# A change to a kernel

A Trainium2 kernel in raw Bass. Each change is traced through the code before it is run; then its result is given, and at the end why.

## The inputs

The reference program's inputs, by name, type and shape:

~~~text
L0_attn_x: float32 [8, 512, 128]
L0_attn_Wq: float32 [128, 1024]
L0_attn_Wk: float32 [128, 1024]
L0_attn_Wv: float32 [128, 1024]
L0_attn_pre_proj: float32 [16, 16]
L0_attn_post_proj: float32 [16, 16]
L0_attn_mem_k: float32 [16, 16, 64]
L0_attn_mem_v: float32 [16, 16, 64]
L0_attn_Wo: float32 [1024, 128]
L0_attn_bo: float32 [128]
L0_ffn_W1: float32 [8, 128, 256]
L0_ffn_b1: float32 [8, 256]
L0_ffn_W3: float32 [8, 128, 256]
L0_ffn_b3: float32 [8, 256]
L0_ffn_W2: float32 [8, 256, 128]
L0_ffn_b2: float32 [8, 128]
L0_ffn_Wg: float32 [128, 8]
L0_ffn_bg: float32 [8]
L0_ffn_Wf: float32 [128, 128]
L0_ffn_bf: float32 [128]
L1_attn_norm_w: float32 [128]
L1_attn_norm_b: float32 [128]
L1_attn_qkv_w: float32 [384, 128]
L1_attn_qkv_b: float32 [384]
L1_attn_proj_w: float32 [128, 128]
L1_attn_proj_b: float32 [128]
L1_ffn_Wr: float32 [128, 8]
L1_ffn_W1: float32 [8, 128, 512]
L1_ffn_b1: float32 [8, 512]
L1_ffn_W2: float32 [8, 512, 128]
L1_ffn_b2: float32 [8, 128]
~~~

## The kernel

This version passes the check below. Parts that the changes do not touch are left out, as marked.

~~~python
import itertools
from contextlib import ExitStack
import numpy as np
import concourse.bass as bass
from concourse import mybir
F32 = mybir.dt.float32
F32R = mybir.dt.float32r
U32 = mybir.dt.uint32
BF16 = mybir.dt.bfloat16
ALU = mybir.AluOpType
ACT = mybir.ActivationFunctionType
AX = mybir.AxisListType
P = 128
B, T, C = 8, 512, 128
NT = T // P
H, DH, NM = 16, 64, 16
HC = H * DH // P
NIT = H // 2
E0, HID0 = 8, 256
E1, HID1 = 8, 512
HM1 = HID1 // P
CAP = int(T / E1 * 1.25)
# ... lines 23 to 30 left out
KEYS = NM + T
UNITS = 2 * NT
# ... lines 33 to 35 left out
GROUPS0 = TILES0 // NT
DUOS0 = TILES0 // 2
CUTS0 = B * T // P
KEEP_AT = (0, 144, 416, 816, 1344)
TURN_AT = (0, 128, 384, 768, 1280)
# ... lines 41 to 43 left out
    def __init__(self, sem, per_row, preset=0):
        self.sem, self.per_row, self.preset = sem, per_row, preset
    def at(self, b, n):
        return b * self.per_row + (n + self.preset)
def build(nc, x, Wq, Wk, Wv, pre, post, mem_k, mem_v, Wo, bo, W1, b1, W3, b3, W2, b2, Wg, bg, Wf, bf,
          norm_w, norm_b, qkv_w, qkv_b, proj_w, proj_b, Wr, V1, c1, V2, c2, out, x0_slots, y0_slots, x_slots, y_slots):
    with ExitStack() as ctx:
# ... lines 51 to 54 left out
        def sem(name):
            return ctx.enter_context(nc.semaphore(name))
        sc = ps("sc", [P, 5, 512])
        tr = ps("tr", [P, 512])
# ... lines 59 to 78 left out
        before = sb("before", [P, P], BF16)
# ... lines 80 to 89 left out
        x1_all = arena[:, 0:4096].rearrange("p (b n) -> p b n", b=B)
# ... lines 91 to 103 left out
        h1 = sb("h1", [P, 2, T])
        hu = sb("hu", [P, 2, T])
        ht = sb("ht", [P, 2, T])
        hh = sb("hh", [P, 2, T])
# ... lines 108 to 117 left out
        xnT = sb("xnT", [P, T])
# ... lines 119 to 123 left out
        tile_e = sb("tile_e", [1, TILES0], mybir.dt.int32)
        x_hl = sb("x_hl", [P, 2, T], F32R)
# ... lines 126 to 134 left out
        attn = sb("attn", [P, TURN_AT[-1]])
        attnT = sb("attnT", [P, TURN_AT[-1]])
        attn_mem = sb("attn_mem", [P, NT, H, NM])
        memT = sb("memT", [P, T])
        y0_pick = sb("y0_pick", [P, 2, NT, C])
        sg = sb("sg", [P, NT, C])
        xn1T = sb("xn1T", [P, T])
# ... lines 142 to 149 left out
        at = sb("at", [P, 4, PICKS])
# ... lines 151 to 159 left out
        v1 = [a[:, i, :] for a in (h1, hu, ht, hh) for i in range(2)]
        k_flat = k_hl[:, :, :, :].rearrange("p a k n -> p (a k n)")
        xT_hl = [[k_flat[:, (2 * i + j) * HALF:(2 * i + j + 1) * HALF] for j in range(2)] for i in range(2)]
        y0_flat = y0_pick[:, :, :, :].rearrange("p k t c -> p (k t c)")
        wv_flat = wv[:, :, :, :].rearrange("p t k c -> p (t k c)")
        lg0 = wv_flat[:, 0:256].rearrange("p (b e) -> p b e", e=E0)
        pr0 = wv_flat[:, 256:512].rearrange("p (b e) -> p b e", e=E0)
        rank0 = wv_flat[:, 512:768].rearrange("p (b e) -> p b e", e=E0)
        slot0 = wv_flat[:, 768:1024].rearrange("p (b e) -> p b e", e=E0)
        cmp0 = [fb[:, 4096 + 1024 * i:4096 + 1024 * (i + 1)].rearrange("p (b i j) -> p b i j", i=E0, j=E0) for i in range(2)]
        chosen0 = sb("chosen0", [P, BLOCKS, E0], BF16)
        ids0 = fb[:, 6144:6656].rearrange("p (i b) -> p i b", b=2 * BLOCKS)
        pk0 = fb[:, 6656:6912].rearrange("p (b e) -> p b e", e=E0)
        pm0 = fb[:, 6912:7168].rearrange("p (b e) -> p b e", e=E0)
        cuts = y0_pick[:, 0, 0, 0:CUTS0]
        over = y0_pick[:, 1, 0:2, :].rearrange("p t c -> p (t c)").rearrange("p (e n) -> p e n", e=E0)
        tiles_e = sb("tiles_e", [P, 3, E0])
        tri_e = sb("tri_e", [P, E0, E0])
# ... lines 178 to 184 stand in the diff
        hh0 = [hh[:, i, :] for i in range(2)]
        hh0T = [attnT[:, i * T:(i + 1) * T] for i in range(2)]
        y0_sb = [wv_flat[:, i * T:(i + 1) * T] for i in range(2)]
        raw13 = v1
        xn0T = [xnT[:, :], facc[:, :, :].rearrange("p t c -> p (t c)")]
        hid = [[h1[:, :, :].rearrange("p a n -> p (a n)")[:, HALF * m:HALF * (m + 1)] for m in range(3)]
               + [hu[:, :, :].rearrange("p a n -> p (a n)")[:, 0:HALF]],
               [hu[:, :, :].rearrange("p a n -> p (a n)")[:, HALF * m:HALF * (m + 1)] for m in (1, 2)]
               + [ht[:, :, :].rearrange("p a n -> p (a n)")[:, HALF * m:HALF * (m + 1)] for m in (0, 1)]]
        y_sb = [wv_flat[:, 384 * i:384 * (i + 1)].rearrange("p (s c) -> p s c", c=C) for i in range(2)]
        hn = [xn, fb[:, 5888:6400].rearrange("p (t c) -> p t c", t=NT)]
        n_flat = n_all[:, :, :, :].rearrange("p a k c -> p (a k c)")
        mt_flat = mt_all[:, :, :, :].rearrange("p a k c -> p (a k c)")
        hnT = [n_flat[:, 1024 + T * i:1024 + T * (i + 1)] for i in range(2)]
        qk = [mt_flat[:, 1024 * i:1024 * (i + 1)].rearrange("p (t k c) -> p t k c", t=NT, k=2) for i in range(2)]
        vT = [n_flat[:, T * i:T * (i + 1)] for i in range(2)]
        aT = [attnT[:, T * i:T * (i + 1)] for i in range(2)]
        cw = sb("cw", [P, 2, C])
# ... lines 203 to 207 left out
        z = [fb[:, 6400:6912], attn[:, 0:T]]
        zt = [attn[:, T:2 * T], memT[:, :]]
# ... lines 210 to 219 left out
        spare = [attn[:, 0:T], attn[:, T:2 * T], attnT[:, 0:T], attnT[:, T:2 * T], flat(xn), flat(xn1)] + [
# ... lines 221 to 233 left out
        x1_in = sem("x1_in")
# ... lines 235 to 244 left out
        su_act = sem("su_act")
        su_done = sem("su_done")
        def sig(name, per_row, preset=0):
            return Signal(sem(name), per_row, preset)
        def sig0(name, preset=0):
            return Signal(sem(name), 0, preset)
        var0_ready = sem("var0_ready")
        rstd0_ready = sem("rstd0_ready")
        xn0_ready = sem("xn0_ready")
        xn0T_ps = sem("xn0T_ps")
        xn0T_ready = sem("xn0T_ready")
        logit0_ps = sem("logit0_ps")
        logit0_ready = sem("logit0_ready")
        gexp0_done = sem("gexp0_done")
        chosen0_ready = sem("chosen0_ready")
        pos0_ps = sem("pos0_ps")
        routed0 = sem("routed0")
        w13_split = sem("w13_split")
# ... lines 263 to 269 stand in the diff
        up0_ps = sem("up0_ps")
        hb0_ready = sem("hb0_ready")
        hu0_ready = sem("hu0_ready")
        th0_ready = sem("th0_ready")
        hh0_ready = sem("hh0_ready")
        hh0T_ps = sem("hh0T_ps")
        hh0T_ready = sem("hh0T_ready")
        y0_ps = sem("y0_ps")
        y0_copied = sem("y0_copied")
        y0_ready = sem("y0_ready")
        y0_stored = [sem("y0_stored0"), sem("y0_stored1")]
        mt_split = sem("mt_split")
        cast_done = sem("cast_done")
        g_split = sem("g_split")
        mem_kept = sig("mem_kept", NIT * UNITS, 4)
        g_ready = [sig("g0_ready", NIT), sig("g1_ready", NIT)]
        key_high = sig("key_high", NIT * 2)
        misc_ready = sig("misc_ready", NIT * 4)
# ... lines 288 to 295 left out
        tr_ready = sig("tr_ready", NIT * UNITS, 4)
# ... lines 297 to 375 left out
        def sum_of(r):
            return flat(xn1) if r == 0 else y0_pick[:, 0, :, :].rearrange("p t c -> p (t c)")
# ... lines 378 to 389 left out
        STAGES = ("turn", "cwT", "qk0", "apply", "qk1", "proj", "v", "cw")
# ... lines 391 to 397 left out
        def c_left(i):
            name, r = stage(i)
            return {"turn": (hT_ready.sem, r + 1), "cwT": (cwT_ready.sem, r + 1), "apply": (aT_ready.sem, r + 1),
# ... lines 401 to 413 left out
        def _(sp):
# ... lines 415 to 442 left out
            sp.dma_start(x0_slots.rearrange("(p r) c -> p (r c)", p=P).rearrange("p (k n) -> p k n", n=T),
                         flat(sg).unsqueeze(1).to_broadcast([P, SLOTS0 * C // P // T, T])).then_inc(slots0_cleared, 16)
            sp.wait_ge(chunk_read, FOLDS * HC)
            sp.wait_ge(su_pe, R_COPIED)
            for a, half in enumerate((h1, hu, ht, hh)):
                for i, w in enumerate((W1, W3)):
# ... lines 449 to 452 left out
            small = [(wf, Wf), (b2T, b2), (bf_b[:, :], row(bf).partition_broadcast(P)), (qkv_raw, qkv_w), (projT[:, :], proj_w),
                     (norm_w_col, column(norm_w)), (norm_b_col, column(norm_b)),
                     (qk_bias[:, :, :].rearrange("p a c -> p (a c)"), row(qkv_b[0:2 * C]).partition_broadcast(P)),
                     (v_bias[:, :], column(qkv_b[2 * C:3 * C])), (pb_b[:, :], row(proj_b).partition_broadcast(P)),
                     (wr[:, :], Wr), (c1c[:, :, :], c1)]
            small += [(w2T[i].rearrange("p e m h -> p e (m h)"), W2[:, 4 * i:4 * i + 4, :]) for i in range(2)]
            assert len(small) == N_S
            for dst, src in small:
                sp.dma_start(dst, src).then_inc(loaded_s, 16)
            for i, b_ in enumerate((b1, b3)):
                sp.dma_start(b13_b[:, :, i * HID0:(i + 1) * HID0],
                             b_.rearrange("(a e) n -> a e n", a=1).to_broadcast([P, E0, HID0])).then_inc(biases_in, 16)
            sp.dma_start(x_slots.rearrange("(p r) c -> p (r c)", p=P).rearrange("p (k n) -> p k n", n=T),
                         flat(sg).unsqueeze(1).to_broadcast([P, SLOTS * C // P // T, T])).then_inc(slots_cleared, 16)
            sp.wait_ge(scattered0, 16 * SCATTERS0)
            def store_y0(q):
                sp.wait_ge(y0_ready, q + 1)
# ... lines 470 to 488 stand in the diff
                sp.dma_start(xn_all[:, bass.ds(b - 1, 1), :].rearrange("p o n -> p (o n)"), flat(xn1)
                             ).then_inc(xn1_kept.sem, 16)
            def next_xn(b):
                sp.wait_ge(xnT_ps.sem, xnT_ps.at(b, 1))
                sp.dma_start(flat(xn), xn_all[:, bass.ds(b + 1, 1), :].rearrange("p o n -> p (o n)")
                             ).then_inc(xn_loaded.sem, 16)
            next_xn(1)
            sp.dma_start(c2_b.rearrange("p e c -> p (e c)"),
                         c2.rearrange("e c -> (e c)").rearrange("(a n) -> a n", a=1).partition_broadcast(P)
                         ).then_inc(v_in, 16)
            for e in range(E1):
                sp.dma_start(v1[e], V1[e]).then_inc(v_in, 16)
                sp.dma_start(v2[:, e, :, :], V2[e].rearrange("(m p) c -> p m c", p=P)).then_inc(v_in, 16)
            keep_xn1(1)
            for b in range(2, B - 1):
                next_xn(b)
                keep_xn1(b)
# ... lines 506 to 529 left out
            for r in range(B):
                sp.wait_ge(out_ready.sem, r + 1)
                sp.dma_start(out[r].rearrange("(t p) c -> p t c", p=P), x1_all[:, r, :].rearrange("p (t c) -> p t c", t=NT)
# ... lines 533 to 535 left out
        def _(pool):
# ... lines 537 to 564 left out
            pool.drain()
            pool.memset(ones_row[:, :], 1.0).then_inc(consts, 1)
            for i in range(2):
                half = slice(16 * i, 16 * i + 16)
                pool.wait_ge(var0_ready, i + 1)
                pool.tensor_tensor(rstd[:, half], veps[:, half], neghalf[:, half], ALU.pow).then_inc(rstd0_ready, 1)
            pool.wait_ge(loaded_n, 16 * N_N)
            for c in range(HC):
                ins = pool.tensor_tensor(
                    mem_scaled[c // 4][:, c % 4, :].rearrange("p (h m) -> p h m", h=H),
                    mem_vT[:, c, :].unsqueeze(1).to_broadcast([P, H, NM]),
                    post_col[:, c, :].unsqueeze(2).to_broadcast([P, H, NM]), ALU.mult)
            ins.then_inc(mem_scaled_ready, 1)
            pool.wait_ge(routed0, 1)
            pool.wait_ge(slots0_cleared, 16)
            def scatter0(i):
                r, n = divmod(i, PICKS)
                pool.indirect_dma_start(
# ... lines 583 to 591 stand in the diff
            casts = itertools.count(1)
            def split(dst, src):
                n = next(casts)
                pool.tensor_copy(dst[0], src).then_inc(cast_done, 1)
                pool.wait_ge(cast_done, n)
                return pool.tensor_tensor(dst[1], src, dst[0], ALU.subtract)
            def split_m(it, k):
                split([mt_hl[:, it, k, w, :] for w in range(2)], mt_all[:, it, k, :]).then_inc(mt_split, 1)
            def split_v1(e):
                split([v1_hl(e, w) for w in range(2)], v1[e]).then_inc(v1_split.sem, 1)
            def next_g(it, k):
                pool.tensor_copy(k_hl[:, :, k, 0:NM], g_hl[:, it % NIT, k, :, :]).then_inc(g_ready[k].sem, 1)
            def picks(b):
                def each(a):
                    return a.unsqueeze(1).to_broadcast([P, 2, NT, E1])
                def as_picks(i):
                    return picked[:, i, :, :].rearrange("p (k t) e -> p k t e", k=2)
                pool.wait_ge(pos_ready.sem, pos_ready.at(b - 1, 1))
# ... lines 610 to 662 left out
            def normalise(b, n, u):
                t = u % NT
                src, dst = keep_slot(kept, u), turn_slot(attn, u)
                it, head = divmod(u, UNITS)
                pool.wait_ge(rden_ready.sem, rden_ready.at(b, n))
                pool.wait_ge(tr_ready.sem, tr_ready.at(b, n - 4))
# ... lines 669 to 679 left out
            def row(b):
# ... lines 681 to 683 left out
                def gather0(n):
                    pool.indirect_dma_start(
                        out=y0_pick[:, n // NT, n % NT, :], out_offset=None, in_=y0_slots,
# ... lines 687 to 691 left out
                for it in range(NIT):
                    for u in range(UNITS):
# ... lines 694 to 709 left out
                        if u == 0:
                            pool.wait_ge(sc_ready.sem, sc_ready.at(b, it * UNITS))
                            pool.nop(nofuse=True)
                            next_g(it, 1)
                        if u == 4 and not (b in (0, B - 1) and it == NIT - 1):
                            pool.wait_ge(sc_ready.sem, sc_ready.at(b, it * UNITS + 4))
                            pool.nop(nofuse=True)
                            next_g(it + 1, 0)
# ... lines 718 to 728 left out
                        if tail and (it, u) == ROOT1_AT.get(b, (3, 1)):
                            root1(b)
                        if tail and (it, u) in PICKS_AT.get(b, ((5, 5), (5, 6), (5, 7), (6, 0), (6, 1))):
                            next(routing)
                        if tail and (it, u) in scatters_at:
                            scatter(scatters_at.index((it, u)))
            for i in range(SCATTERS0_AHEAD):
                scatter0(i)
            pool.wait_ge(g_split, 1)
            next_g(0, 0)
            row(0)
            normalise(1, 0, -1)
            for d in range(DUOS0):
                q = d // 2
                pool.wait_ge(hb0_ready, d + 1)
                if d >= 2:
                    pool.wait_ge(hh0_ready, d - 1)
                pool.tensor_tensor(hu0[d % 2].rearrange("p (j n) -> p j n", j=2), hb0[d % 2][:, :, 0:HID0],
# ... lines 747 to 758 stand in the diff
            pool.wait_ge(slots_cleared, 16)
            for b in range(1, B):
                row(b)
            normalise(B, 0, -1)
            root(B)
            root1(B)
            for _ in picks(B):
                pass
            for n in range(PICKS):
                scatter(n)
            for r in range(B):
                if r % (B // 2) == 0:
                    for half in range(2):
                        pool.wait_ge(y_stored[half], 32 * (E1 // 2) * (r // (B // 2) + 1))
                if r >= 3:
                    pool.wait_ge(z_ready.sem, r - 2)
                for n in range(PICKS):
                    pool.indirect_dma_start(
# ... lines 777 to 781 left out
        def _(act):
# ... lines 783 to 797 left out
            for r in range(B):
# ... lines 799 to 801 left out
                act.activation(xn0T[r % 2], (tr, sa)[r % 2][:, :], ACT.Copy).then_inc(xn0T_ready, 1)
# ... lines 803 to 838 left out
            def high0(q):
                act.wait_ge(xg0_turned, q + 1)
                if q >= 2:
                    act.wait_ge(up0_ps, 2 * (q - 1))
                act.activation(x0T_hl[q % 2][0], tr[:, :], ACT.Copy).then_inc(x0T_high, 1)
# ... lines 844 to 848 left out
            def turned0(d):
# ... lines 850 to 852 left out
                act.activation(hh0T[d % 2], sa[:, :], ACT.Copy).then_inc(hh0T_ready, 1)
            def y0_out(q):
# ... lines 855 to 857 left out
                act.activation(y0_sb[q % 2], mbs[q % 2], ACT.Copy).then_inc(y0_copied, 1)
# ... lines 859 to 861 left out
            def x_turned(b):
                act.wait_ge(xnT_ps.sem, xnT_ps.at(b, 1))
                act.activation(xnT[:, :], tr[:, :], ACT.Copy).then_inc(xnT_ready.sem, 1)
            def x_highs(b):
                act.wait_ge(xnT_ready.sem, xnT_ready.at(b, 1))
                act.wait_ge(sc_ready.sem, sc_ready.at(b, 0))
                act.activation(x_hl[:, 0, :], xnT[:, :], ACT.Copy).then_inc(x_high.sem, 1)
# ... lines 869 to 875 left out
            def turned(b, n, u):
                t = u % NT
                act.wait_ge(tr_ready.sem, tr_ready.at(b, n))
                act.wait_ge(av_done.sem, av_done.at(b, n - 4))
                act.activation(turn_slot(attnT, u), tr[:, 0:P * (t + 1)], ACT.Copy).then_inc(attnT_ready.sem, 1)
            def mem_turned(b, g):
                act.wait_ge(memT_ps.sem, memT_ps.at(b, g + 1))
                act.activation(memT[:, :], tr[:, :], ACT.Copy).then_inc(memT_ready.sem, 1)
            def row_tail(b):
# ... lines 885 to 890 left out
                act.activation(xn1T[:, :], tr[:, :], ACT.Copy).then_inc(xn1T_ready.sem, 1)
                yield
                act.wait_ge(logit_ps.sem, logit_ps.at(b - 1, 1))
                act.activation(lg1[:, :, :], tr[:, 0:NT * E1].rearrange("p (t e) -> p t e", t=NT), ACT.Copy
# ... lines 895 to 900 left out
                act.activation(pos[:, :, :].rearrange("p t e -> p (t e)"), tr[:, 0:NT * E1], ACT.Copy
# ... lines 902 to 908 left out
            def row(b, rest=None):
# ... lines 910 to 917 left out
                for it in range(NIT):
                    for u in range(UNITS):
# ... lines 920 to 925 left out
                        if it == NIT - 1 and u == 7 and not last:
                            x_highs(b + 1)
# ... lines 928 to 936 left out
                        if it == NIT - 1 and u == 5 and not last:
                            x_turned(b + 1)
# ... lines 939 to 948 left out
            x_turned(0)
            x_highs(0)
            evict(7)
            row(0)
            rest = row_tail(1)
            for u in (-3, -2, -1):
                turned(1, u + 1, u)
            next(rest)
            copied(w2f[:, 0:2, :, :].rearrange("p e m c -> p (e m c)"), mb[:, :], 4, scale=0.5)
            copied(w2f[:, 2:4, :, :].rearrange("p e m c -> p (e m c)"), bank(2), 5, scale=0.5)
            next(rest)
            copied(w2f[:, 4:6, :, :].rearrange("p e m c -> p (e m c)"), bank(3), 6, scale=0.5)
            high0(0)
            copied(w2f[:, 6:8, :, :].rearrange("p e m c -> p (e m c)"), bank(4), 7, scale=0.5)
            for q in range(2):
                copied(b2f_b[:, 4 * q:4 * q + 4, :].rearrange("p e c -> p (e c)"), bank(q), 8 + q)
            for d in range(DUOS0 + 3):
                if d % 2 == 0 and d // 2 + 1 < GROUPS0:
                    high0(d // 2 + 1)
                if 1 <= d <= DUOS0:
# ... lines 969 to 978 stand in the diff
            for u in (-3, -2, -1):
                turned(B, u + 1, u)
            def high(n):
                act.wait_ge(xg_turned.sem, n + 1)
                act.activation(xT_hl[n % 2][0], tr[:, 0:HALF], ACT.Copy).then_inc(xT_ready.sem, 1)
            def relu(n, m):
                act.wait_ge(up_ps.sem, HM1 * n + m + 1)
                if n >= 2:
                    act.wait_ge(down_ps.sem, n - 1)
                act.activation(hid[n % 2][m], bank(m)[:, 0:HALF], ACT.Relu, bias=c1c[:, n % E1, m:m + 1]
                               ).then_inc(up_act.sem, 1)
            def evacuate_c(i):
                name, r = stage(i)
                if name == "turn":
                    act.wait_ge(hT_ps.sem, r + 1)
                    act.activation(hnT[r % 2], c_bank(i), ACT.Copy).then_inc(hT_ready.sem, 1)
                if name == "v":
                    act.wait_ge(v_ps.sem, r + 1)
                    act.activation(vT[r % 2], c_bank(i), ACT.Identity, bias=v_bias[:, 0:1]).then_inc(vT_ready.sem, 1)
                if name == "cw":
                    act.wait_ge(cmax_ready.sem, r + 1)
                    act.activation(cw[:, r % 2, :], c_bank(i)[:, 0:C], ACT.Exp, bias=cmax[:, r % 2:r % 2 + 1],
                                   scale=float(1.0 / np.sqrt(T))).then_inc(cexp_done.sem, 1)
# ... lines 1002 to 1043 left out
        def _(dve):
            for s in (mem_kept, kept_ready, attn_ready, tr_ready, attnT_ready, av_done):
# ... lines 1046 to 1148 left out
            dve.tensor_copy(tile_e[:, :], tile_f)
# ... lines 1150 to 1156 left out
                ins = dve.tensor_copy(take0[:, :, k * NT:(k + 1) * NT], by_block(1, k).rearrange("p (b t) -> p b t", t=NT))
            ins.then_inc(routed0, 1)
            dve.wait_ge(loaded_n, 16 * N_N)
            dve.tensor_reduce(same_slot, ident[:, :].rearrange("p (h m) -> p m h", m=NM), AX.X, ALU.add)
            dve.drain()
            for g in range(2):
                ins = dve.scalar_tensor_tensor(out=pre_mix[:, g, :, :], in0=pre_row[:, g, :].unsqueeze(2).to_broadcast([P, H, NM]),
                                               scalar=float(DH) ** -0.5,
                                               in1=same_slot.unsqueeze(1).to_broadcast([P, H, NM]), op0=ALU.mult, op1=ALU.mult)
            ins.then_inc(mix_ready, 1)
            scale_chunks(4)
            dve.wait_ge(su_act, G_COPIED)
            dve.tensor_tensor(g_hl[:, :, :, 1, :], bank(3)[:, 0:H * NM].rearrange("p (a k m) -> p a k m", a=NIT, k=2),
                              g_hl[:, :, :, 0, :], ALU.subtract).then_inc(g_split, 1)
            scale_chunks(6)
            def low13(e):
                dve.wait_ge(w13_high, e + 1)
                dve.tensor_tensor(w13_hl[:, e, 1, :], raw13[e], w13_hl[:, e, 0, :], ALU.subtract).then_inc(w13_split, 1)
# ... lines 1175 to 1186 stand in the diff
            def silu0(d):
                dve.wait_ge(th0_ready, d + 1)
                dve.scalar_tensor_tensor(out=hh0[d % 2], in0=hh0[d % 2], scalar=1.0, in1=hu0[d % 2],
                                         op0=ALU.add, op1=ALU.mult).then_inc(hh0_ready, 1)
            def x_lows(b):
                dve.wait_ge(x_high.sem, x_high.at(b, 1))
                dve.tensor_tensor(x_hl[:, 1, :], xnT[:, :], x_hl[:, 0, :], ALU.subtract).then_inc(x_low.sem, 1)
            def keys_low(b, it, k):
                dve.wait_ge(key_high.sem, key_high.at(b, 2 * it + k + 1))
                dve.nop(nofuse=True)
                dve.tensor_tensor(k_hl[:, 1, k, NM:KEYS], mb[:, :], k_hl[:, 0, k, NM:KEYS], ALU.subtract
                                  ).then_inc(misc_free.sem, 1)
            def top(b, n, u):
                t = u % NT
                src, w = score_slot(u)
                dve.wait_ge(sc_ready.sem, sc_ready.at(b, n))
                dve.nop(nofuse=True)
                dve.max(top8[:, t, :], src).then_inc(top_done.sem, 1)
# ... lines 1205 to 1217 left out
            def row_gate(b):
                dve.wait_ge(y0_taken.sem, y0_taken.at(b, 16 * PICKS))
                for t in range(NT):
                    dve.scalar_tensor_tensor(out=facc[:, t, :], in0=y0_pick[:, 0, t, :], scalar=p0_pick[:, bass.ds(b, 1), t],
# ... lines 1222 to 1224 left out
                for t in range(NT):
                    ins = dve.scalar_tensor_tensor(out=facc[:, t, :], in0=y0_pick[:, 1, t, :],
# ... lines 1227 to 1234 left out
            def row_tail(b):
# ... lines 1236 to 1241 left out
                x1 = x1_all[:, bass.ds(r, 1), :].rearrange("p o n -> p (o n)")
# ... lines 1243 to 1246 left out
                for t in range(NT):
                    dve.bn_stats(stats[:, t, :], x1_all[:, bass.ds(r, 1), t * C:(t + 1) * C].rearrange("p o n -> p (o n)"))
# ... lines 1249 to 1259 left out
                for t in range(NT):
                    ins = dve.tensor_scalar(xn1[:, t, :], x1_all[:, bass.ds(r, 1), t * C:(t + 1) * C].rearrange("p o n -> p (o n)"),
# ... lines 1262 to 1331 left out
                            keep(b, v, v - 1)
                        if b == 0 and u == 6:
                            low13(it)
                        if b == 1 and (it, u) in GATE_AT0:
                            next(gating0)
                        if b and (it, u) in GATE_AT:
                            next(gating)
                        if (it, u) in tail_at:
                            next(rest)
            x_lows(0)
            row(0)
            keep(1, 0, -1)
            dve.wait_ge(su_pe, SU_BIASES)
            dve.tensor_tensor(qk_bias[:, :, :].rearrange("p a c -> p (a c)"), sa[:, 0:2 * C],
                              qk_bias[:, :, :].rearrange("p a c -> p (a c)"), ALU.add)
            dve.tensor_tensor(v_bias[:, :], sa[:, 2 * C:2 * C + 1], v_bias[:, :], ALU.add)
            dve.tensor_scalar(qkvT[:, :, :].rearrange("p a c -> p (a c)"), qkv_raw, norm_w_col, None, ALU.mult
# ... lines 1349 to 1358 stand in the diff
                    low0(d // 2 + 1)
            dve.wait_ge(x1_in, 16 * B)
            x_lows(1)
            for b in range(1, B):
                row(b)
            keep(B, 0, -1)
            def low(n):
                dve.wait_ge(xT_ready.sem, n + 1)
                dve.tensor_tensor(xT_hl[n % 2][1], tr[:, 0:HALF], xT_hl[n % 2][0], ALU.subtract).then_inc(xT_low.sem, 1)
            def relu(n, m):
                dve.wait_ge(up_ps.sem, HM1 * n + m + 1)
                if n >= 2:
                    dve.wait_ge(down_ps.sem, n - 1)
                dve.tensor_scalar(hid[n % 2][m], bank(m)[:, 0:HALF], c1c[:, n % E1, m:m + 1], 0.0, ALU.add, ALU.max
                                  ).then_inc(up_dve.sem, 1)
            def y_of(n):
                dve.wait_ge(down_ps.sem, n + 1)
# ... lines 1376 to 1409 left out
            def gate(r):
                s1, x1 = xn_all[:, r, :], x1_all[:, r, :]
# ... lines 1412 to 1419 left out
            def evacuate_c(i):
# ... lines 1421 to 1438 left out
                if name == "cw":
# ... lines 1440 to 1442 left out
                    dve.tensor_scalar(cmax[:, r % 2:r % 2 + 1], cmax[:, r % 2:r % 2 + 1], float(-1.0 / np.sqrt(T)), None,
# ... lines 1444 to 1488 left out
        def _(pe):
# ... lines 1490 to 1497 left out
            def turn(dst, src):
                for t in range(NT):
                    ins = pe.transpose(dst[:, t * P:(t + 1) * P], src[:, t * C:(t + 1) * C], ident[:, :])
                return ins
            pe.wait_ge(consts, 1)
            pe.wait_ge(loaded_v, 16 * N_V)
            for r in range(B + 1):
                if r < B:
# ... lines 1506 to 1508 left out
                    turn((tr, sa)[r % 2], xn_all[:, r, :]).then_inc(xn0T_ps, 1)
# ... lines 1510 to 1546 left out
            for g in range(2):
                for c in range(HC):
                    ins = pe.matmul(mb[:, g * C:(g + 1) * C], mem_scaled[c // 4][:, c % 4, g * P:(g + 1) * P],
                                    wo_sb[:, c, :], start=(c == 0), stop=(c == HC - 1))
            ins.then_inc(su_pe, 1)
            fold(6)
            def w2_fold(q, dst):
                for j in range(4):
                    ins = pe.matmul(dst[:, j * C:(j + 1) * C], w2T[q // 2][:, 2 * (q % 2) + j // 2, j % 2, :], wf,
                                    start=True, stop=True)
                ins.then_inc(su_pe, 1)
            def b2_fold(q, dst):
                for j in range(4):
                    ins = pe.matmul(dst[:, j * C:(j + 1) * C], b2T[:, 4 * q + j:4 * q + j + 1].to_broadcast([P, P]), wf,
                                    start=True, stop=True)
                ins.then_inc(su_pe, 1)
            def biases_fold(dst):
                pe.matmul(dst[:, 0:2 * C], norm_b_col.to_broadcast([P, P]), qkv_raw[:, 0:2 * C], start=True, stop=True)
                pe.matmul(dst[:, 2 * C:2 * C + 1], qkv_raw[:, 2 * C:3 * C], norm_b_col, start=True, stop=True
                          ).then_inc(su_pe, 1)
            def turned0(q):
                pe.wait_ge(xg0_loaded[q % 2], 16 * (q // 2 + 1))
# ... lines 1569 to 1588 stand in the diff
                    pe.wait_ge(hh0T_ready, d)
                turn(sa, hh0[d % 2]).then_inc(hh0T_ps, 1)
            def down0(d):
                q = d // 2
                pe.wait_ge(hh0T_ready, d + 1)
                if d % 2 == 0 and q >= 2:
                    pe.wait_ge(y0_copied, q - 1)
                for j in range(2):
                    i = 2 * d + j
                    e = tile_of[i]
                    for m in range(2):
                        ins = pe.matmul(mbs[q % 2][:, (i % NT) * C:(i % NT + 1) * C],
                                        hh0T[d % 2][:, (2 * j + m) * P:(2 * j + m + 1) * P],
                                        w2f[:, bass.ds(e, 1), m, :].rearrange("p o c -> p (o c)"),
                                        start=(m == 0), stop=(m == 1))
                ins.then_inc(y0_ps, 1)
            def scores(b, n, u):
                t = u % NT
# ... lines 1607 to 1613 left out
                for lo, hi in ((0, cut), (cut, w)):
                    if lo == hi:
                        continue
                    for i, (a, m) in enumerate(PARTS):
# ... lines 1618 to 1621 left out
            def turned(b, n, u, tr_left=None):
# ... lines 1623 to 1625 left out
                src = turn_slot(attn, u)
                for j in range(t + 1):
                    ins = pe.transpose(tr[:, j * P:(j + 1) * P], src[:, j * P:(j + 1) * P], ident[:, :])
                ins.then_inc(tr_ready.sem, 1)
            def attend(b, n, u):
                t = u % NT
                k = u % UNITS // NT
                if t == 0:
                    pe.wait_ge(*misc_left(b, u // UNITS, f"values{k}"))
                pe.wait_ge(attnT_ready.sem, attnT_ready.at(b, n))
                src = turn_slot(attnT, u)
                for j in range(t + 1):
                    ins = pe.matmul(sa[:, t * C:(t + 1) * C], src[:, j * P:(j + 1) * P], wv[:, j, k, :],
                                    start=False, stop=False, skip_group_check=True)
                ins.then_inc(av_done.sem, 1)
            def misc(b, it, name, guard, pieces):
                pe.wait_ge(*guard)
                for at, width, lhsT, rhs, start, stop in pieces:
                    ins = pe.matmul(mb[:, at:at + width], lhsT, rhs, start=start, stop=stop)
# ... lines 1645 to 1651 stand in the diff
                return misc(b, it, f"keys{k}", guard, [(0, T, mt_hl[:, it, k, w, :], x_hl[:, m, :], i == 0, i == 2)
                                                       for i, (w, m) in enumerate(PARTS)])
            def values(b, it, k, guard):
                return misc(b, it, f"values{k}", guard, [(t * C, C, xnT[:, t * P:(t + 1) * P], n_all[:, it, k, :], True, True)
                                                         for t in range(NT)])
            def x_turned(b, guard):
                if guard is not None:
                    pe.wait_ge(*guard)
                if b:
                    pe.wait_ge(xn_loaded.sem, xn_loaded.at(b - 1, 16))
                    pe.nop(nofuse=True)
                turn(tr, flat(xn) if b else xn_all[:, 0, :]).then_inc(xnT_ps.sem, 1)
                return xnT_ready.sem, xnT_ready.at(b, 1)
            def mem_turned(b, g, guard):
                pe.wait_ge(*guard)
                pe.wait_ge(mem_kept.sem, mem_kept.at(b, NIT * UNITS * (g + 1) // 2))
                for t in range(NT):
                    ins = pe.transpose(tr[:, t * P:(t + 1) * P],
# ... lines 1670 to 1678 left out
            def xn1_turned(b, guard):
# ... lines 1680 to 1682 left out
                turn(tr, flat(xn1)).then_inc(xn1T_ps.sem, 1)
                return xn1T_ready.sem, xn1T_ready.at(b - 1, 1)
            def logits(b, guard):
                pe.wait_ge(*guard)
                pe.wait_ge(xn1T_ready.sem, xn1T_ready.at(b - 1, 1))
                for t in range(NT):
                    ins = pe.matmul(tr[:, t * E1:(t + 1) * E1], xn1T[:, t * P:(t + 1) * P], wr[:, :], start=True, stop=True)
                ins.then_inc(logit_ps.sem, 1)
                return lg1_read.sem, lg1_read.at(b - 1, 1)
            def positions(b, guard):
                pe.wait_ge(*guard)
                pe.wait_ge(chosen_ready.sem, chosen_ready.at(b - 1, 1))
                for t in range(NT):
                    for s in range(t + 1):
                        ins = pe.matmul(tr[:, t * E1:(t + 1) * E1], before[:, :] if s == t else ones_h[:, :],
                                        chosen[:, s, :], start=(s == 0), stop=(s == t))
                ins.then_inc(pos_ps.sem, 1)
                return pos_ready.sem, pos_ready.at(b - 1, 1)
            ROUTE_AT = ((2, 2), (3, 2), (5, 2))
            ROUTE_AT1 = ((3, 2), (3, 6), (6, 2))
            def row(b):
                tail, last = b > 1, b in (0, B - 1)
                route_at = (ROUTE_AT if tail else ROUTE_AT1) if b else (None,) * 3
                guard = (misc_free.sem, misc_free.at(b, 0)) if tail else (xnT_ready.sem, xnT_ready.at(b, 1))
                tr_left = None
                if tail:
                    turned(b, -2, -3)
# ... lines 1710 to 1715 stand in the diff
                for it in range(NIT):
                    for u in range(UNITS):
                        v = it * UNITS + u
                        scores(b, v + 1, v)
                        if u == 3:
                            guard = values(b, it, 0, guard)
                        if u == 7 and it + 1 < NIT:
                            guard = values(b, it, 1, guard)
                        if it == 0 and u < 3:
                            if tail:
                                if u == 0:
                                    turned(b, 0, -1)
                                    attend(b, -1, -2)
                                if u == 1:
                                    attend(b, 0, -1)
                                if u == 2:
                                    mem_attend(b - 1, 1).then_inc(s0_ready.sem, 1)
                        else:
# ... lines 1734 to 1760 left out
                        if it == NIT - 1 and u == 5 and not last:
                            tr_left = x_turned(b + 1, turned_by)
            pe.wait_ge(xn0T_ready, B)
            x_turned(0, None)
# ... lines 1765 to 1778 left out
            turned(1, 0, -1)
            attend(1, -1, -2)
            w2_fold(2, bank(3))
            attend(1, 0, -1)
            mem_turned(0, 1, (attnT_ready.sem, attnT_ready.at(1, 0)))
            w2_fold(3, bank(4))
            b2_fold(0, bank(0))
            mem_attend(0, 1).then_inc(s0_ready.sem, 1)
            turned0(0)
            b2_fold(1, bank(1))
            pe.wait_ge(sa_read.sem, sa_read.at(0, 1))
            biases_fold(sa)
            pe.wait_ge(su_act, SU_COPIES)
            pe.wait_ge(w13_split, E0)
            for d in range(DUOS0 + 3):
                if d < DUOS0:
                    up0(d)
                if d % 2 == 0 and d // 2 + 1 < GROUPS0:
# ... lines 1797 to 1807 stand in the diff
                turned(B, u + 1, u)
                attend(B, u, u - 1)
            attend(B, 0, -1)
            guard = mem_turned(B - 1, 1, (attnT_ready.sem, attnT_ready.at(B, 0)))
            def turned_in(n, guard=None):
                pe.wait_ge(xg_loaded[n % 2], 32 * (n // 2 + 1))
                pe.wait_ge(*(guard or (xT_low.sem, n)))
                for s in range(3):
                    w = P if s < 2 else HALF - 2 * P
                    ins = pe.transpose(tr[:, s * P:s * P + w], xg[n % 2][0:w, s, :], ident[0:w, 0:w])
                ins.then_inc(xg_turned.sem, 1)
            def up(n, m):
                if m == 0:
                    pe.wait_ge(xT_low.sem, n + 1)
                if n:
                    pe.wait_ge(*((up_dve.sem, 2 * (n - 1) + m // 2 + 1) if m % 2 else (up_act.sem, 2 * (n - 1) + m // 2 + 1)))
                for i, (w, x_) in enumerate(PARTS):
                    ins = pe.matmul(bank(m)[:, 0:HALF], v1_hl(n % E1, w)[:, m * P:(m + 1) * P], xT_hl[n % 2][x_],
# ... lines 1826 to 1839 left out
            def c_slot(i):
# ... lines 1841 to 1846 left out
                if name == "turn":
                    pe.wait_ge(hn_ready.sem, r + 1)
                    turn(out_, flat(hn[r % 2])).then_inc(hT_ps.sem, 1)
# ... lines 1850 to 1924 left out
def kernel(**inputs):
# ... lines 1926 to 1929 left out
    for name in _INS:
# ... lines 1931 to 1933 left out
        elif name in _ROWS_OF_HEADS:
            a = a.T.reshape(HC, P, C).transpose(1, 0, 2)
        elif name in _MEMORY:
            a = a.reshape(HC, 2, NM, DH).transpose(1, 3, 0, 2).reshape(P, HC, NM)
        elif name in _TURNED:
            a = a.T
# ... lines 1940 to 1944 left out
    args.append(nc.dram_tensor("out", (B, T, C), F32, kind="ExternalOutput").ap())
    for name, n in (("x0_slots", SLOTS0), ("y0_slots", SLOTS0), ("x_slots", SLOTS), ("y_slots", SLOTS)):
        args.append(nc.dram_tensor(name, (n, C), F32, kind="Internal").ap())
# ... lines 1948 to 1950 left out
~~~

## The check

Each version is built for the chip and then run in the instruction-level simulator with its race detector on. The run must end, and the outputs must be finite and agree with the reference within bounds. A version can fail by a data race, a semaphore race, a deadlock, NaN or inf, wrong values, a read of memory that it has not written, or a refusal by the build. The simulator fills memory that was never written with NaN and refuses most reads of bytes that still belong to an earlier tile.

## Change 1, to the kernel above

~~~diff
--- before.py
+++ after.py
@@ -178,7 +178,7 @@
         tile_no = memT[0:1, 0:TILES0]
         tile_cmp = y0_pick[0:1, :, :, :].rearrange("p k t c -> p (k t c)")[:, 0:TILES0 * E0].rearrange("p (n e) -> p n e", e=E0)
         tile_f = memT[0:1, 128:128 + TILES0]
-        xg0 = [y0_pick[:, i, :, :] for i in range(2)]
+        xg0 = [y0_pick[:, i, :, :] for i in range(2)] + [attn[:, i * T:(i + 1) * T].rearrange("p (s c) -> p s c", c=C) for i in range(2)]
         x0T_hl = [[x_hl[:, i, :] for i in range(2)], [k_hl[:, i, 0, 0:T] for i in range(2)]]
         hb0 = [a[:, :, :] for a in (h1, hu)]
         hu0 = [ht[:, i, :] for i in range(2)]
@@ -263,7 +263,7 @@
         w13_high = sem("w13_high")
         slots0_cleared = sem("slots0_cleared")
         scattered0 = sem("scattered0")
-        xg0_loaded = [sem("xg0_loaded0"), sem("xg0_loaded1")]
+        xg0_loaded = [sem(f"xg0_loaded{i}") for i in range(4)]
         xg0_turned = sem("xg0_turned")
         x0T_high = sem("x0T_high")
         x0T_low = sem("x0T_low")
@@ -470,19 +470,21 @@
                 sp.dma_start(y0_slots[q * T:(q + 1) * T].rearrange("(s p) c -> p s c", p=P),
                              y0_sb[q % 2].rearrange("p (s c) -> p s c", c=C)).then_inc(y0_stored[q % 2], 16)
             for q in range(GROUPS0):
-                if q >= 2:
-                    sp.wait_ge(xg0_turned, q - 1)
-                sp.dma_start(xg0[q % 2], x0_slots[q * T:(q + 1) * T].rearrange("(s p) c -> p s c", p=P)
-                             ).then_inc(xg0_loaded[q % 2], 16)
+                if q == 2:
+                    sp.wait_ge(tr_ready.sem, tr_ready.at(1, 0))
                 if q >= 4:
-                    store_y0(q - 4)
-                if q == 2:
+                    sp.wait_ge(xg0_turned, q - 3)
+                sp.dma_start(xg0[q % 4], x0_slots[q * T:(q + 1) * T].rearrange("(s p) c -> p s c", p=P)
+                             ).then_inc(xg0_loaded[q % 4], 16)
+                if q >= 7:
+                    store_y0(q - 7)
+                if q == 4:
                     sp.wait_ge(su_pe, SU_BIASES)
                     sp.wait_ge(raw_read, 1)
-                if 2 <= q < B + 2:
-                    sp.dma_start(x1_all[:, q - 2, :].rearrange("p (t c) -> p t c", c=C),
-                                 x[q - 2].rearrange("(t p) c -> p t c", p=P)).then_inc(x1_in, 16)
-            for q in range(GROUPS0 - 4, GROUPS0):
+                if 4 <= q < B + 4:
+                    sp.dma_start(x1_all[:, q - 4, :].rearrange("p (t c) -> p t c", c=C),
+                                 x[q - 4].rearrange("(t p) c -> p t c", p=P)).then_inc(x1_in, 16)
+            for q in range(GROUPS0 - 7, GROUPS0):
                 store_y0(q)
             def keep_xn1(b):
                 sp.wait_ge(xn1_ready.sem, xn1_ready.at(b - 1, 1))
@@ -583,9 +585,9 @@
                     out=x0_slots, out_offset=bass.IndirectOffsetOnAxis(ap=take0[:, r, n:n + 1], axis=0),
                     in_=xn_all[:, r, (n % NT) * C:(n % NT + 1) * C], in_offset=None).then_inc(scattered0, 16)
             def y0_bias(q):
+                es = [pool.value_load(tile_e[0:1, NT * q + j:NT * q + j + 1], min_val=0, max_val=E0 - 1) for j in range(NT)]
                 pool.wait_ge(y0_copied, q + 1)
-                for j in range(NT):
-                    e = pool.value_load(tile_e[0:1, NT * q + j:NT * q + j + 1], min_val=0, max_val=E0 - 1)
+                for j, e in enumerate(es):
                     y = y0_sb[q % 2][:, j * C:(j + 1) * C]
                     ins = pool.tensor_tensor(y, y, b2f_b[:, bass.ds(e, 1), :].rearrange("p o c -> p (o c)"), ALU.add)
                 ins.then_inc(y0_ready, 1)
@@ -747,12 +749,12 @@
                                    hb0[d % 2][:, :, HID0:2 * HID0], ALU.mult).then_inc(hu0_ready, 1)
                 if d % 2 and q >= 2:
                     y0_bias(q - 2)
+            pool.wait_ge(up0_ps, DUOS0)
+            next_g(0, 0)
             for q in (GROUPS0 - 2, GROUPS0 - 1):
                 y0_bias(q)
-            pool.wait_ge(up0_ps, DUOS0)
             split_m(0, 0)
             split_m(0, 1)
-            next_g(0, 0)
             take_puts(0)
             for half in range(2):
                 pool.wait_ge(y0_stored[half], 16 * (GROUPS0 // 2))
@@ -969,10 +971,11 @@
                     tanh0(d - 1)
                 if 2 <= d < DUOS0 + 2:
                     turned0(d - 2)
+                if d == DUOS0:
+                    x_turned(1)
+                    x_highs(1)
                 if d >= 4 and d % 2 == 0:
                     y0_out(d // 2 - 2)
-            x_turned(1)
-            x_highs(1)
             row(1, rest)
             for b in range(2, B):
                 row(b, row_tail(b))
@@ -1175,12 +1178,14 @@
             def low0(q):
                 dve.wait_ge(x0T_high, q + 1)
                 dve.tensor_tensor(x0T_hl[q % 2][1], tr[:, :], x0T_hl[q % 2][0], ALU.subtract).then_inc(x0T_low, 1)
+            experts_of = {}
+            def load_experts(d):
+                experts_of[d] = [dve.value_load(tile_e[0:1, 2 * d + j:2 * d + j + 1], min_val=0, max_val=E0 - 1) for j in range(2)]
             def hidden0(d):
                 dve.wait_ge(up0_ps, d + 1)
                 if d >= 2:
                     dve.wait_ge(hu0_ready, d - 1)
-                for j in range(2):
-                    e = dve.value_load(tile_e[0:1, 2 * d + j:2 * d + j + 1], min_val=0, max_val=E0 - 1)
+                for j, e in enumerate(experts_of.pop(d)):
                     ins = dve.tensor_tensor(hb0[d % 2][:, j, :], bank(2 * (d % 2) + j),
                                             b13_b[:, bass.ds(e, 1), :].rearrange("p o n -> p (o n)"), ALU.add)
                 ins.then_inc(hb0_ready, 1)
@@ -1349,10 +1354,13 @@
                               ).then_inc(raw_read, 1)
             dve.wait_ge(biases_in, 32)
             dve.wait_ge(routed0, 1)
+            load_experts(0)
             low0(0)
             for d in range(DUOS0 + 1):
                 if d < DUOS0:
                     hidden0(d)
+                if d + 1 < DUOS0:
+                    load_experts(d + 1)
                 if d:
                     silu0(d - 1)
                 if d % 2 == 0 and d // 2 + 1 < GROUPS0:
@@ -1569,20 +1577,26 @@
                 pe.wait_ge(*((x0T_low, q) if q else (memT_ready.sem, memT_ready.at(0, 2))))
                 turn(tr, xg0[q % 2].rearrange("p s c -> p (s c)")).then_inc(xg0_turned, 1)
             tile_of = {}
+            def load_experts(d):
+                for i in (2 * d, 2 * d + 1):
+                    tile_of[i] = pe.value_load(tile_e[0:1, i:i + 1], min_val=0, max_val=E0 - 1)
             def up0(d):
                 q = d // 2
+                if d == 0:
+                    load_experts(0)
                 pe.wait_ge(x0T_low, q + 1)
                 if d >= 2:
                     pe.wait_ge(hb0_ready, d - 1)
                 for j in range(2):
                     i = 2 * d + j
-                    e = pe.value_load(tile_e[0:1, i:i + 1], min_val=0, max_val=E0 - 1)
-                    tile_of[i] = e
+                    e = tile_of[i]
                     for n, (w, x_) in enumerate(PARTS):
                         ins = pe.matmul(bank(2 * (d % 2) + j), x0T_hl[q % 2][x_][:, (i % NT) * P:(i % NT + 1) * P],
                                         w13_hl[:, bass.ds(e, 1), w, :].rearrange("p o n -> p (o n)"),
                                         start=(n == 0), stop=(n == 2))
                 ins.then_inc(up0_ps, 1)
+                if d + 1 < DUOS0:
+                    load_experts(d + 1)
             def hh_turned0(d):
                 pe.wait_ge(hh0_ready, d + 1)
                 if d:
@@ -1645,7 +1659,7 @@
                 ins.then_inc(misc_ready.sem, 1)
                 return misc_left(b, it, name)
             def keys(b, it, k, guard):
-                if b == 0:
+                if b == 0 or (b == 1 and it == 0):
                     return misc(b, it, f"keys{k}", guard, [(0, T, mt_all[:, it, k, :], xnT[:, :], True, True)])
                 if b == 1:
                     pe.wait_ge(mt_split, 2 * it + k + 1)
@@ -1710,6 +1724,8 @@
                     attend(b, -3, -4)
                 pe.wait_ge(x_low.sem, x_low.at(b, 1))
                 guard = keys(b, 0, 0, guard)
+                if b == 1:
+                    pe.wait_ge(y0_copied, GROUPS0)
                 if tail:
                     turned(b, -1, -2)
                     attend(b, -2, -3)
@@ -1797,11 +1813,11 @@
                     turned0(d // 2 + 1)
                 if 2 <= d < DUOS0 + 2:
                     hh_turned0(d - 2)
+                if d == DUOS0:
+                    x_turned(1, (x0T_low, GROUPS0))
                 if d >= 3:
                     down0(d - 3)
-            pe.wait_ge(y0_copied, GROUPS0)
-            pe.wait_ge(hh0T_ready, DUOS0)
-            x_turned(1, None)
+            pe.wait_ge(y0_copied, GROUPS0 - 1)
             for b in range(1, B):
                 row(b)
             for u in (-3, -2, -1):
~~~

### Trace

**Step 1. The hunks in order.**
- `xg0` grows from two slots (`y0_pick`) to four; slots 2 and 3 are `attn[:, 0:512]` and `attn[:, 512:1024]`.
- `xg0_loaded` becomes four semaphores.
- SP group loop: load q goes to `xg0[q % 4]` and increments `xg0_loaded[q % 4]`; it waits `xg0_turned >= q - 3` from q = 4, waits `tr_ready.at(1, 0)` at q = 2; stores trail by 7; the `x1_in` loads shift by two.
- Pool `y0_bias` hoists its register loads; `next_g(0, 0)` and the `up0_ps` wait move ahead of the last two biases.
- ACT runs `x_turned(1)`, `x_highs(1)` inside the loop at d = DUOS0.
- DVE and PE preload expert numbers one duo ahead.
- - PE `keys` for row 1, it 0 uses the unsplit `mt_all`; a `y0_copied` wait goes after the first of those keys.
- PE `x_turned(1, ...)` moves to d = DUOS0; the waits before row 1 become `y0_copied >= GROUPS0 - 1`.

**Step 2. Are slots 2 and 3 free when load 2 writes them?**
`turned(1, 0, -1)` on PE is the last row-0 reader of `attn` among the printed lines. `tr_ready` has 64 per row and preset 4, so `at(1, 0)` is 68. Row 0's first unit gives 5 and unit 63 gives 68, which is u = -1. The transposes of u = -3 and -2 are earlier on PE, and matmuls complete in program order as the Trainium skill's tensor engine page states. The pool's writes to those slots precede those transposes. SP's `sp.wait_ge(tr_ready.sem, tr_ready.at(1, 0))` closes this side.

At the other end, row 1's `normalise` writes `attn` on the pool after `pool.wait_ge(up0_ps, DUOS0)`, and on PE every `turned0` precedes the last `up0`. That side is ordered too.

**Step 3. Does the consumer follow the four slots?**
The producer writes:
`sp.dma_start(xg0[q % 4], x0_slots[...]).then_inc(xg0_loaded[q % 4], 16)`.
The consumer `turned0(q)` is printed as:
`pe.wait_ge(xg0_loaded[q % 2], 16 * (q // 2 + 1))`, and the hunk at 1569 leaves
`turn(tr, xg0[q % 2].rearrange("p s c -> p (s c)")).then_inc(xg0_turned, 1)` as context. Both still go modulo 2.

Run by hand:
- Loads 0 to 3 go without a turned count: `xg0_loaded` becomes 16, 16, 16, 16 in the four semaphores.
- `turned0(0)`: `xg0_loaded[0] >= 16`, met. `xg0_turned` = 1.
- Load 4 needs `xg0_turned >= 1`; it overwrites slot 0, `xg0_loaded[0]` = 32.
- `turned0(1)`: `xg0_loaded[1] >= 16`, met. `xg0_turned` = 2. Load 5 goes to slot 1, `xg0_loaded[1]` = 32.
- `turned0(2)`: needs `xg0_loaded[0] >= 32`, met by load 4. It transposes slot 0, which holds group 4, not group 2. `xg0_turned` = 3.
- `turned0(3)`: needs `xg0_loaded[1] >= 32`, met by load 5, and reads group 5. `xg0_turned` = 4.
- `turned0(4)`: needs `xg0_loaded[0] >= 48`. That takes loads 0, 4 and 8. Load 8 waits `xg0_turned >= 5`, and the fifth increment is `turned0(4)` itself.

So PE waits for SP and SP waits for PE.

**Step 4. Is there another increment that could free it?**
`xg0_turned` is incremented only in `turned0`; `xg0_loaded[i]` only in the SP loop. GROUPS0 must exceed 8 for load 8 to exist: TILES0's line is left out. The two picks of each of B*T = 4096 tokens fill 64 tiles of 128, so at least 16 groups are needed if both picks take slots, as the two-slot `y0_pick` and `2 * BLOCKS` indices indicate. Were GROUPS0 smaller but above 4, `turned0(4)` would still want 48 with no load 8 to give it. The wait is unmeetable either way.

**Step 5. Is the hang actually reached?**
SP at q = 4 waits `su_pe >= SU_BIASES` and `raw_read`, both from `biases_fold` and the DVE work after it, which PE issues before the duo loop. At q = 7 SP waits `xg0_turned >= 4` and then `store_y0(0)` waits `y0_ready >= 1`. PE calls `turned0(4)` at d = 6, after `down0(2)` at d = 5, so group 0's `y0_ps` is complete; ACT reaches `y0_out(0)` at d = 4 and the pool `y0_bias(0)` at d = 5. SP therefore gets to q = 8 and stops there. Nothing earlier blocks, and PE never passes d = 6.

**Step 6. Is there a race met on the way?**
Loads 2 and 6 both write `attn[:, 0:512]`. No instruction waits on `xg0_loaded[2]`, since PE uses indices 0 and 1 only. Load 6 is issued after `xg0_turned >= 3`, which implies loads 0, 1 and 4 landed, but not load 2. The Trainium skill's DMA page says two DMAs on one queue are not ordered in their writes. So an unordered write pair exists before the hang, about two groups earlier. In time load 2 would long have landed; whether the detector reports a same-queue pair does not show in the printed lines. It is a second consequence of the same missing index change.

**Step 7. The remaining places, briefly.**
`x_highs(1)` writes `x_hl`, the even `x0T_hl`; ACT's wait on `xnT_ready` follows PE's `x_turned(1)`, issued after every `up0`. That closes. PE's `x_turned(1)` writes `tr` after `x0T_low >= GROUPS0`, so the last DVE reader of `tr` is done.

The dropped `hh0T_ready >= DUOS0` is repeated by `down0(DUOS0 - 1)`, whose wait is `d + 1` = DUOS0.

Row 1's first keys write `mb` after only `y0_copied >= GROUPS0 - 1`; whether the last group sits in `mb` depends on `mbs`, left out. `mt_all` with `xnT` is the form row 0 already uses, with F32 operands. `next_g(0, 0)` rewrites `k_hl` after `up0_ps >= DUOS0`, its last reader.

The expert preloads on PE and DVE fill `tile_of` and `experts_of` before each use: duo 0 explicitly, d + 1 at the end of duo d.

**Step 8. Weighing.**
The values read at q = 2 and 3 belong to the wrong groups, but the run would not reach a comparison. The unordered loads 2 and 6 are a possible report, depending on the detector's view of one queue. The cycle between `turned0(4)` and load 8 holds on every schedule. The forecast is a hang, with a race report as the alternative.

Verdict before the run: it deadlocks (chance of passing: 2 in 100).

### Result

The version deadlocked.

~~~text
DeadlockException: Deadlock detected!
simulate(): machine quiescent with 7 timeline(s) still parked — deadlock:
  Core 0: SP waits for PE, PE waits for SP.
  Core 0: SP is stuck at I-129 (DMACopy, kernel.py:477): xg0_turned (Sem144) is 4 and must be >= 5. PE I-20177 (Matmult, kernel.py:1508) would add 1, but comes 4 instructions after I-20173, where PE is stuck; 13 more instructions would add to it.
  Core 0: PE is stuck at I-20173 (EventSemaphore, just before kernel.py:1508): xg0_loaded0 (Sem140) is 32 and must be >= 48. SP I-129 (DMACopy, kernel.py:477) would add 16, but SP is stuck at it; 2 more instructions would add to it.
  Core 0: DVE is stuck at I-11332 (TensorScalarPtr, kernel.py:1194): th0_ready (Sem150) is 5 and must be >= 6. ACT I-6617 (Activation, kernel.py:850) would add 1, but comes 3 instructions after I-6613, where ACT is stuck; 30 more instructions would add to it.
  Core 0: PL is stuck at I-1050 (EventSemaphore, just before kernel.py:748): hb0_ready (Sem148) is 7 and must be >= 8. DVE I-11344 (TensorTensor, kernel.py:1189) would add 1, but comes 6 instructions after I-11332, where DVE is stuck; 28 more instructions would add to it.
  Core 0: ACT is stuck at I-6613 (EventSemaphore, just before kernel.py:845): xg0_turned (Sem144) is 4 and must be >= 5. PE I-20177 (Matmult, kernel.py:1508) would add 1, but comes 4 instructions after I-20173, where PE is stuck; 13 more instructions would add to it.
~~~

## Trying a fix

Step 3 found it: PE still indexes modulo 2, so `turned0(4)` wants `xg0_loaded0` at 48 while it is 32, and SP's load 8 wants `xg0_turned` at 5 while it is 4. The repair must make the wait and the transposed slot follow SP's modulo 4.

~~~diff
--- before.py
+++ after.py
@@ -1574,7 +1574,7 @@
                           ).then_inc(su_pe, 1)
             def turned0(q):
-                pe.wait_ge(xg0_loaded[q % 2], 16 * (q // 2 + 1))
+                pe.wait_ge(xg0_loaded[q % 4], 16 * (q // 4 + 1))
                 pe.wait_ge(*((x0T_low, q) if q else (memT_ready.sem, memT_ready.at(0, 2))))
-                turn(tr, xg0[q % 2].rearrange("p s c -> p (s c)")).then_inc(xg0_turned, 1)
+                turn(tr, xg0[q % 4].rearrange("p s c -> p (s c)")).then_inc(xg0_turned, 1)
             tile_of = {}
             def load_experts(d):
~~~

`turned0(4)` now needs 32 in `xg0_loaded[0]`, which loads 0 and 4 supply, and each group is read from its own slot. Load 6 follows `turned0(2)`, which waits for load 2, so that write pair is ordered too. The remaining risk lies in what the hang hid: `attn` reused at row 1, row 1's keys in `mb` after `GROUPS0 - 1` copies, and `mbs`, which is left out. These look closed, so a pass is likely. Chance of passing: 84 in 100.

The patched version passed the check.

The run confirms that the hang is gone and that no second fault shows in the check; the patched version was not run on a chip. The patch cures the fault: both waits can now be met and each group is read from its own slot. It gives up no part of the change. The forecast's view that row 1's keys in `mb` look closed rested on the left-out `mbs`; no run tested that hunk alone.

## Why change 1 failed

The rule comes from the code: a wait must count the increments that its own semaphore really gets, and a reader must use the slot that its loads fill. Before the change both sides went modulo 2, so `16 * (q // 2 + 1)` agreed with the loads.

A chip would be harmed: these two waits cannot be met there either, and the Trainium skill's page on hangs names unsatisfiable semaphore waits as a cause.

The trace in hindsight. The forecast was right, and by the real cause. Step 3 decided it, with its hand count of the increments and the fifth `xg0_turned` held by `turned0(4)`.

Step 4 estimated at least 16 groups without the `TILES0` line; the message gives 4 + 1 + 13 = 18 turns, so load 8 exists. The result also settles Step 5: the run does reach the cycle. Step 7's doubt over `mbs` rested on left-out lines; the patched version's pass is the only evidence on it.

Step 6's second fault is not borne out. No race was reported, although loads 2 and 6 had both been issued when the run stopped. Step 6 rightly says that two DMAs on one queue are not ordered in their writes, but it leaves out the semaphore increments: an engine's increment lands only after every earlier write from that engine. Loads 2 and 4 each span 128 partitions and so use all 16 engines, and `turned0(2)` waits for the full count of load 4, which SP issues after load 2. So load 2 has landed before `xg0_turned` reaches 3 and frees load 6. The patched version orders the pair directly, since `turned0(2)` there waits for load 2 itself.

To carry over. When a change deepens a ring of buffers with one semaphore per slot, check that every consumer's slot index, semaphore index and wait count use the new depth, and count one full lap past the old depth by hand.
